# A change to a kernel

A Trainium2 kernel in raw Bass. Each change is traced through the code before it is run; then its result is given, and at the end why.

## The inputs

From the reference program:

~~~python
kernel_name = 'mk_xattn_seq_d4_seqx_r8_168a00'
~~~

The reference program's inputs, by name, type and shape:

~~~text
x: float32 [4, 256, 128]
ctx_1024: float32 [4, 256, 128]
pos_BxS2: int32 [4, 256]
L0_xattn_Wq: float32 [128, 128]
L0_xattn_bq: float32 [128]
L0_xattn_Wk: float32 [128, 128]
L0_xattn_Wv: float32 [128, 128]
L0_xattn_bv: float32 [128]
L0_xattn_Wo: float32 [128, 128]
L0_xattn_bo: float32 [128]
L1_xattn_attn_qkv_w: float32 [128, 384]
L1_xattn_attn_qkv_b: float32 [384]
L1_xattn_attn_proj_w: float32 [128, 128]
L1_xattn_attn_proj_b: float32 [128]
L1_xattn_crs_qkv_w: float32 [128, 384]
L1_xattn_crs_qkv_b: float32 [384]
L1_xattn_crs_proj_w: float32 [128, 128]
L1_xattn_crs_proj_b: float32 [128]
L1_xattn_mlp_fc1_w: float32 [128, 512]
L1_xattn_mlp_fc1_b: float32 [512]
L1_xattn_mlp_fc2_w: float32 [512, 128]
L1_xattn_mlp_fc2_b: float32 [128]
L1_xattn_ada_w: float32 [128, 1152]
L1_xattn_ada_b: float32 [1152]
L2_xattn_W_qkv: float32 [384, 128]
L2_xattn_b_qkv: float32 [384]
L2_xattn_W_o: float32 [128, 128]
L2_xattn_b_o: float32 [128]
L2_xattn_ln_gamma: float32 [128]
L2_xattn_ln_beta: float32 [128]
L3_xattn_Wq: float32 [128, 128]
L3_xattn_bq: float32 [128]
L3_xattn_Wk: float32 [128, 128]
L3_xattn_bk: float32 [128]
L3_xattn_Wv: float32 [128, 128]
L3_xattn_bv: float32 [128]
L3_xattn_Wo: float32 [128, 128]
L3_xattn_bo: float32 [128]
L3_xattn_ln_gamma: float32 [128]
L3_xattn_ln_beta: float32 [128]
~~~

## The kernel

This version passes the check below. Parts that the changes do not touch are left out, as marked.

~~~python
from contextlib import ExitStack
import numpy as np
import concourse.bass as bass
import concourse.mybir as mybir
F32 = mybir.dt.float32
BF16 = mybir.dt.bfloat16
I32 = mybir.dt.int32
ALU = mybir.AluOpType
ACT = mybir.ActivationFunctionType
AX = mybir.AxisListType
B, T, D = 4, 256, 128
H, DH = 16, 8
P = 128
NT = T // P
# ... lines 15 to 17 left out
UNITS = PHASES * B
MAX_POS = 512
POS_CHUNKS = MAX_POS // P
PARTS = 3
SLOTS = ((0, 2), (1, 1), (2, 0), (0, 1), (1, 0), (0, 0))
# ... lines 23 to 26 left out
STACK_BUFS = 3
BANK = 512
CHUNK = BANK
SMALL_BUFS, MAX_BUFS, SCORE_BUFS = 2, 2, 3
PROB_BUFS = 8
W_NAMES = ["q0", "q0r", "k0", "k0r", "v0", "o0",
# ... lines 33 to 36 left out
W_AT = {n: i for i, n in enumerate(W_NAMES)}
W_GROUPS = (("q0", "o0"), ("q1", "fc2d"), ("ada0", "ada8"), ("q3", "o4"))
V_NAMES = (["bq0", "bq0r", "bv0", "bq1", "bk1", "bv1", "bq2", "bk2", "bv2", "bq3", "bk3", "bv3",
            "bq4", "bk4", "bv4", "g4", "b4"] + [f"fc1_{i}" for i in range(4)] + [f"ada_{i}" for i in range(9)])
# ... lines 41 to 48 stand in the diff
    return PAIRS if halves(u // B) else 2 * PAIRS
def n_chunks(u):
    return PAIRS if halves(u // B) else H
def group_of_chunk(n):
    u = 0
    while n >= n_chunks(u):
# ... lines 55 to 60 stand in the diff
        self.free = dict(pe=0, act=0, dve=0, pool=0, dma=0)
    def run(self, engine, after, cost):
        self.free[engine] = max(self.free[engine], after) + cost
        return self.free[engine]
    def waits(self, st):
# ... lines 66 to 71 stand in the diff
            need += [("placed", "q", u), ("placed", "k", u)]
            if self.count["max"] >= MAX_BUFS:
# ... lines 74 to 99 left out
        elif kind in ("q", "k", "v"):
            if phase == 0 and kind != "v":
# ... lines 102 to 117 stand in the diff
            need.append(("silu",))
        elif kind == "unstack":
# ... lines 120 to 140 left out
        elif kind in ("fc1_lo", "fc1_hi"):
            need.append(("norm_t", u))
        elif kind == "fc2":
            need.append(("fc1_hi", u))
        elif kind == "x_t":
# ... lines 146 to 152 stand in the diff
            t = max(t, self.done[name])
        return t
    def append(self, st, t):
        kind, u = (st[1], st[2]) if st[0] == "small" else st[:2]
        phase = u // B
        done, run = self.done, self.run
        self.steps.append(st)
        short = halves(phase)
        if kind == "norm":
            t = run("dve", t, 550)
            done["norm", u, st[2]] = t
            if phase == 3 and st[2] == 0:
                t = run("dve", t, 1700)
                done["new_x", u] = t
                done["var", u, 1] = t
            return
# ... lines 169 to 175 stand in the diff
            pe *= 2
        t = run("pe", t, pe) + 180
        if st[0] in self.count:
# ... lines 179 to 194 left out
        elif kind in ("q", "k"):
            if phase == 0:
                t = run("dve", t, 720)
                full = run("dve", t, 400)
# ... lines 199 to 212 stand in the diff
        elif kind == "out_proj":
            t = run("dve", t, 350)
# ... lines 215 to 219 left out
        elif kind == "fc2":
            t = run("dve", t, 350)
            done["mlp_added", u] = run("dve", t, 350) + 150
# ... lines 223 to 232 stand in the diff
def make_schedule():
    units = range(UNITS)
    streams = [
        [s for u in units for s in [(k, u, i) for i in range(2) for k in ("rstd", "norm")] + [("small", "norm_t", u)]
# ... lines 237 to 251 stand in the diff
        for rank, (stream, i) in enumerate(zip(streams, at)):
            if i < len(stream):
# ... lines 254 to 264 left out
def build(nc, a):
    steps = make_schedule()
    order = {}
    seen = {}
    for st in steps:
        assert st not in order, st
        order[st] = seen.get(st[0], 0)
        seen[st[0]] = order[st] + 1
    def no(*step):
        return order[step]
    with ExitStack() as ctx:
        def sb(name, shape, dt=F32):
            return ctx.enter_context(nc.sbuf_tensor(name, shape, dt))
        def sem(name):
            return ctx.enter_context(nc.semaphore(name))
        w = sb("w", [P, len(W_NAMES), D])
        vec = sb("vec", [P, len(V_NAMES)])
        rows = sb("rows", [P, len(R_NAMES), D])
        const = sb("const", [P, C_COLS])
# ... lines 284 to 292 stand in the diff
        ctx_t = sb("ctx_t", [P, B, T])
        silu = sb("silu", [P, 4, 2 * B])
# ... lines 295 to 301 stand in the diff
        q_f = sb("q_f", [P, 2, 2, T])
        rope_a = sb("rope_a", [P, T])
        rope_b = sb("rope_b", [P, T])
        split_r = sb("split_r", [P, 2, T])
# ... lines 306 to 309 left out
        v_cols = sb("v_cols", [P, STACK_BUFS, NT, H, 32])
        neg_max = sb("neg_max", [P, 2, NT, 2, PAIRS])
# ... lines 312 to 320 stand in the diff
        heads_t = sb("heads_t", [P, T])
        base = sb("base", [P, 2, NT, D])
        base_mlp = sb("base_mlp", [P, 2, NT, D])
# ... lines 324 to 329 left out
        rstd = sb("rstd", [P, NT])
# ... lines 331 to 335 left out
        ps_smalls = [ctx.enter_context(nc.psum_tensor(f"ps_small{i}", [P, BANK], F32)) for i in range(SMALL_BUFS)]
        const_loaded = sem("const_loaded")
        w_loaded = [sem(f"w_loaded{i}") for i in range(len(W_GROUPS))]
# ... lines 339 to 341 left out
        rows_loaded = sem("rows_loaded")
        pos_loaded = sem("pos_loaded")
        q_placed = [sem(f"q_placed{i}") for i in range(STACK_BUFS)]
        k_placed = [sem(f"k_placed{i}") for i in range(STACK_BUFS)]
        max_placed = [sem(f"max_placed{i}") for i in range(STACK_BUFS)]
        out_stored = sem("out_stored")
        k_cleared = sem("k_cleared")
# ... lines 349 to 355 stand in the diff
        quant_abs = sem("quant_abs")
        quant_ready = sem("quant_ready")
        gate_bias_ready = sem("gate_bias_ready")
        small_ready = sem("small_ready")
        small_used = [sem(f"small_used{i}") for i in range(SMALL_BUFS)]
# ... lines 361 to 367 left out
        first_part = sem("first_part")
        roped = sem("roped")
        q_split = sem("q_split")
        k_split = sem("k_split")
        base_ready = sem("base_ready")
        base_mlp_ready = sem("base_mlp_ready")
# ... lines 374 to 376 left out
        rstd_ready = sem("rstd_ready")
        norm_ready = sem("norm_ready")
        dve_chain = sem("dve_chain")
        pool_chain = sem("pool_chain")
# ... lines 381 to 391 left out
        def used(n):
            return small_used[n % SMALL_BUFS], n // SMALL_BUFS + 1
# ... lines 394 to 400 stand in the diff
        def kv_source(u):
            return src_t if halves(u // B) else ctx_t
        def keys_tile(phase, s):
            return s if phase == 1 else 1 - s
        def part_views(kind, u):
            if kind == "q":
                return [(slice(0, P), [q_parts[:, u % 2, j, :] for j in range(PARTS)])]
            return [(slice(64 * par, 64 * par + 64), [k_parts[64 * par:64 * par + 64, u % 2, j, par, :] for j in range(PARTS)])
                    for par in range(2)]
# ... lines 410 to 415 stand in the diff
            return x_updated, u - B + 1
        @block.sync
        def _(sp):
            def load_w(g):
                lo, hi = W_AT[W_GROUPS[g][0]], W_AT[W_GROUPS[g][1]] + 1
                sp.dma_start(w[:, lo:hi, :], a["w"][:, lo * D:hi * D].rearrange("p (a b) -> p a b", b=D)
                             ).then_inc(w_loaded[g], 16)
            sp.dma_start(const[:, :], a["const"]).then_inc(const_loaded, 16)
            load_w(0)
            sp.dma_start(src_t[:, :, :], a["x_t"].rearrange("b c t -> c b t")).then_inc(src_loaded, 16)
            sp.dma_start(x[:, :, :, :].rearrange("p b n c -> p (b n) c"),
                         a["x"].rearrange("b (n p) c -> p (b n) c", p=P)).then_inc(x_loaded, 16)
            load_w(2)
# ... lines 429 to 440 stand in the diff
                            sp.dma_start(q_stack[r:r + SLOT_ROWS, buf, :, :], q_parts[:, u % 2, q_part, :]
                                         ).then_inc(q_placed[buf], 16)
                        else:
# ... lines 444 to 452 stand in the diff
                    b = st[2] % B
                    sp.wait_ge(*used(no(*st)))
                    sp.dma_start(a["out"][b].rearrange("(n p) c -> p n c", p=P), x[:, b, :, :]
                                 ).then_inc(out_stored, 16)
            sp.wait_ge(out_stored, 16 * B)
        @block.gpsimd
        def _(pool):
            chain = [0]
            def link(ins):
                chain[0] += 1
                ins.then_inc(pool_chain, 1)
                pool.wait_ge(pool_chain, chain[0])
# ... lines 465 to 470 left out
            def set_buffers(buf):
                r = slice(MAX_ROW, MAX_ROW + MAX_ROWS)
                r_even = slice(MAX_ROW, MAX_ROW + MAX_ROWS // 2)
                link(nc.gpsimd.memset(k_stack[r, buf, 1::2, :], 1.0))
                link(nc.gpsimd.memset(k_stack[r_even, buf, 1::2, :].bitcast(F32), 0.0))
                link(nc.gpsimd.memset(k_stack[r, buf, 0::2, :].bitcast(F32), 0.0))
                nc.gpsimd.memset(k_stack[r_even, buf, 0::2, :], 1.0).then_inc(ones_set, 1)
                pool.wait_ge(ones_set, buf + 1)
                link(nc.gpsimd.memset(v_cols[:, buf, :, :, :].rearrange("p n h c -> p (n h c)"), 0.0))
                for i in range(2):
                    v = v_cols[:, buf, :, :, :].rearrange("p n (g r) c -> p (n g) r c", g=2)[:, :, 4 * i:4 * i + 4, 16 * i + 8:16 * i + 16]
# ... lines 482 to 509 stand in the diff
                    if phase == 0 and b == 0:
                        pool.wait_ge(x_loaded, 16)
                        pool.wait_ge(rows_loaded, 16)
# ... lines 513 to 516 left out
                    if u >= 2:
# ... lines 518 to 542 stand in the diff
                return nc.tensor.matmul(out, lhs_t, rhs, start=start, stop=stop, **k)
            pe.wait_ge(const_loaded, 16)
            for st in steps:
                if st[0] == "max":
                    _, u, i = st
                    n = no(*st)
                    phase = u // B
                    buf = u % STACK_BUFS
                    if i == 0:
                        s_, n_ = until(q_placed, u)
                        pe.wait_ge(s_, 16 * len(SLOTS) * n_)
                        s_, n_ = until(k_placed, u)
# ... lines 555 to 627 left out
                elif st[0] == "small":
                    _, kind, u = st
                    n = no(*st)
                    phase, b = divmod(u, B)
                    if n >= SMALL_BUFS:
                        pe.wait_ge(*used(n - SMALL_BUFS))
# ... lines 634 to 648 stand in the diff
                        for i, k in enumerate((0, 1, 3, 4, 6, 7)):
                            last = mm(out[:, 2 * B * i:2 * B * (i + 1)], W(f"ada{k}"), silu[:, 3, :])
# ... lines 651 to 653 left out
                    elif kind == "gamma":
                        pe.wait_ge(quant_abs, 1)
# ... lines 656 to 709 left out
                            last = nc.tensor.transpose(out[:, qt * P:(qt + 1) * P], x[:, b, qt, :], ident)
# ... lines 711 to 718 stand in the diff
            act.wait_ge(ctx_loaded, 16)
            nc.scalar.activation(silu[:, 0, :].rearrange("p (b s) -> p b s", b=B), ctx_t[:, :, 0:2], ACT.Exp,
                                 scale=-1.0).then_inc(silu_exp, 1)
            act.wait_ge(rows_loaded, 32)
            for st in steps:
                if st[0] == "score":
                    _, u, c = st
                    n = no(*st)
                    act.wait_ge(scored, n + 1)
                    if n >= PROB_BUFS:
                        act.wait_ge(valued, no("value", *group_of_chunk(n - PROB_BUFS)) + 1)
                    nc.scalar.activation(probs[:, n % PROB_BUFS, :], ps_score[n % SCORE_BUFS][:, :], ACT.Exp, scale=SCALE
                                         ).then_inc(exped, 1)
                elif st[0] == "value" and st[2] == 3:
                    u = st[1]
                    act.wait_ge(valued, 4 * u + 4)
                    if u:
                        act.wait_ge(small_ready, no("small", "unstack", u - 1) + 1)
                    nc.scalar.activation(heads_raw[:, :], ps_heads[:, :], ACT.Copy).then_inc(heads_copied, 1)
                elif st[0] == "small":
                    _, kind, u = st
# ... lines 740 to 751 stand in the diff
                            act.wait_ge(k_cleared, 1)
                        f = q_f[:, u % 2, 0 if kind == "q" else 1, :]
                        if phase:
                            act.wait_ge(small_ready, n + 1)
                            nc.scalar.activation(f, ps_small[:, 0:T], ACT.Identity, bias=V(f"b{kind}{phase}"))
                            for half, part in part_views(kind, u):
                                last = nc.scalar.activation(part[0], ps_small[half, 0:T], ACT.Identity,
                                                            bias=V(f"b{kind}{phase}")[half, :])
                            last.then_inc(small_used[n % SMALL_BUFS], 1)
                        else:
                            act.wait_ge(roped, 2 * u + turn(kind, u))
# ... lines 763 to 795 left out
                    elif kind in ("fc1_lo", "fc1_hi"):
# ... lines 797 to 801 left out
                        last.then_inc(small_used[n % SMALL_BUFS], 1)
                    elif kind == "x_t":
                        act.wait_ge(small_ready, n + 1)
                        nc.scalar.activation(src_t[:, b, :], ps_small[:, 0:T], ACT.Copy).then_inc(small_used[n % SMALL_BUFS], 1)
        @block.vector
        def _(dve):
            chain = [0]
            def link(ins):
# ... lines 810 to 819 stand in the diff
                for qt in range(NT):
# ... lines 821 to 825 left out
                nc.vector.tensor_scalar(var_eps[:, :], mean_var[:, :, 1], eps, None, ALU.add).then_inc(var_ready, 1)
            def norm_apply(src):
                for qt in range(NT):
                    last = nc.vector.tensor_scalar(normed[:, qt, :], src[:, qt, :], mean_var[:, qt, 0:1],
# ... lines 830 to 861 stand in the diff
                link(nc.vector.reciprocal(quant_s[:, 0, :], quant_s[:, 2, :]))
# ... lines 863 to 870 left out
                nc.vector.tensor_tensor(wt, wt, quant[:, :, :], ALU.add).then_inc(quant_ready, 1)
            for st in steps:
                if st[0] == "max":
                    _, u, i = st
# ... lines 875 to 908 left out
                elif st[0] == "small":
                    _, kind, u = st
                    n = no(*st)
                    ps_small = ps_smalls[n % SMALL_BUFS]
                    phase, b = divmod(u, B)
                    if kind in ("q", "k") and phase == 0:
# ... lines 915 to 921 stand in the diff
                        if kind == "q":
                            if u == 0:
                                dve.wait_ge(rows_loaded, 32)
# ... lines 925 to 930 left out
                        last.then_inc(small_used[n % SMALL_BUFS], 1)
# ... lines 932 to 941 stand in the diff
                            last = nc.vector.tensor_scalar(mods[:, k, :], ps_small[:, 2 * B * k:2 * B * (k + 1)],
                                                           V(f"ada_{(0, 1, 3, 4, 6, 7)[k]}"), float(k % 2), ALU.add, ALU.add)
                        last.then_inc(small_used[n % SMALL_BUFS], 1)
# ... lines 945 to 951 stand in the diff
                        dve.wait_ge(*used(n))
                        quantise()
                    elif kind == "max_t":
                        dve.wait_ge(small_ready, n + 1)
                        if u >= 2:
                            s_, n_ = until(max_placed, u - 2)
                            dve.wait_ge(s_, 16 * n_)
                        nc.vector.tensor_copy(max_rows[:, u % 2, :], ps_small[:, :].bitcast(BF16)[0:32, 0:T]).then_inc(small_used[n % SMALL_BUFS], 1)
                    elif kind == "unstack":
                        dve.wait_ge(small_ready, n + 1)
# ... lines 962 to 1001 left out
def host_layout(inp):
    i = {k: np.asarray(v) for k, v in inp.items()}
    par, d, pair = np.meshgrid(np.arange(2), np.arange(DH), np.arange(PAIRS), indexing="ij")
    stack = (DH * (2 * pair + par) + d).ravel()
    rot = (DH * (2 * pair + par) + (d + DH // 2) % DH).ravel()
    g, j, ii, dd = np.meshgrid(np.arange(2), np.arange(4), np.arange(2), np.arange(DH), indexing="ij")
    headrow = (DH * (8 * g + 4 * ii + j) + dd).ravel()
    def col(wt, k):
        return wt[:, k * D:(k + 1) * D]
    w = {"q0": i["L0_xattn_Wq"].T[:, stack], "q0r": i["L0_xattn_Wq"].T[:, rot], "k0": i["L0_xattn_Wk"].T[:, stack],
         "k0r": i["L0_xattn_Wk"].T[:, rot], "v0": i["L0_xattn_Wv"].T, "o0": i["L0_xattn_Wo"].T[headrow]}
    v = {"bq0": i["L0_xattn_bq"][stack], "bq0r": i["L0_xattn_bq"][rot], "bv0": i["L0_xattn_bv"][headrow]}
    for p, n in ((1, "attn"), (2, "crs")):
        qkv, bias = i[f"L1_xattn_{n}_qkv_w"], i[f"L1_xattn_{n}_qkv_b"].reshape(3, D)
        w.update({f"q{p}": col(qkv, 0)[:, stack], f"k{p}": col(qkv, 1)[:, stack], f"v{p}": col(qkv, 2),
                  f"o{p}": i[f"L1_xattn_{n}_proj_w"][headrow]})
        v.update({f"bq{p}": bias[0][stack], f"bk{p}": bias[1][stack], f"bv{p}": bias[2][headrow]})
    for k in range(4):
        w[f"fc1{'abcd'[k]}"] = col(i["L1_xattn_mlp_fc1_w"], k)
        w[f"fc2{'abcd'[k]}"] = i["L1_xattn_mlp_fc2_w"][k * D:(k + 1) * D]
        v[f"fc1_{k}"] = i["L1_xattn_mlp_fc1_b"][k * D:(k + 1) * D]
    for k in range(9):
        w[f"ada{k}"] = col(i["L1_xattn_ada_w"], k)
        v[f"ada_{k}"] = i["L1_xattn_ada_b"][k * D:(k + 1) * D]
    qkv, bias = i["L2_xattn_W_qkv"].T, i["L2_xattn_b_qkv"].reshape(3, D)
    w.update({"q3": col(qkv, 0)[:, stack], "k3": col(qkv, 1)[:, stack], "v3": col(qkv, 2), "o3": i["L2_xattn_W_o"].T[headrow]})
    v.update({"bq3": bias[0][stack], "bk3": bias[1][stack], "bv3": bias[2][headrow]})
    w.update({"q4": i["L3_xattn_Wq"].T[:, stack], "k4": i["L3_xattn_Wk"].T[:, stack], "v4": i["L3_xattn_Wv"].T,
              "o4": i["L3_xattn_Wo"].T[headrow]})
    v.update({"bq4": i["L3_xattn_bq"][stack], "bk4": i["L3_xattn_bk"][stack], "bv4": i["L3_xattn_bv"][headrow],
              "g4": i["L3_xattn_ln_gamma"], "b4": i["L3_xattn_ln_beta"]})
    ada_b = i["L1_xattn_ada_b"].reshape(9, D)
    r = {"bo0": i["L0_xattn_bo"], "bo1": i["L1_xattn_attn_proj_b"], "bo2": i["L1_xattn_crs_proj_b"],
         "bfc2": i["L1_xattn_mlp_fc2_b"], "bo3": i["L2_xattn_b_o"], "g3": i["L2_xattn_ln_gamma"],
         "b3": i["L2_xattn_ln_beta"], "bo4": i["L3_xattn_bo"], "gate1": ada_b[2], "gate2": ada_b[5], "gate3": ada_b[8]}
    return {"x": i["x"], "x_t": np.ascontiguousarray(i["x"].transpose(0, 2, 1)),
            "ctx_t": np.ascontiguousarray(i["ctx_1024"].transpose(0, 2, 1)), "pos": i["pos_BxS2"],
            "w": np.concatenate([w[n] for n in W_NAMES], axis=1),
# ... lines 1040 to 1054 stand in the diff
    from concourse import mybir as _mybir
# ... lines 1056 to 1062 stand in the diff
    aps["out"] = nc.dram_tensor("out_0", (B, T, D), F32, kind="ExternalOutput").ap()
    build(nc, aps)
    r = _run(nc, [arrays], core_ids=[0])
    return r.results[0]["out_0"]
~~~

## The check

Each version is built for the chip and then run in the instruction-level simulator with its race detector on. The run must end, and the outputs must be finite and agree with the reference within bounds. A version can fail by a data race, a semaphore race, a deadlock, NaN or inf, wrong values, a read of memory that it has not written, or a refusal by the build. The simulator fills memory that was never written with NaN and refuses most reads of bytes that still belong to an earlier tile. The race detector takes semaphore waits and drains, with what follows from them, as order. Queue order serves between TensorE's matmuls and transposes, except in the row-tile case below; on another engine it does not order a compute instruction's write after an earlier compute instruction's read, whatever the distance. It also counts as data races, when nothing orders them, two engines on one PSUM bank and 32-partition quadrant, reads included; two matmuls from different row tiles of one tiling mode into one bank and quadrant; and two Pool instructions in which different Q7 cores both read or both write the same 16 partitions, the cores being counted from each operand's start partition. A wait on an engine's compute instruction covers its earlier compute instructions. Most reads of SBUF or PSUM bytes last written under another tensor's name are refused, padding included.

## Change 1, to the kernel above

~~~diff
--- before.py
+++ after.py
@@ -41,8 +41,10 @@
 V_AT = {n: i for i, n in enumerate(V_NAMES)}
 R_NAMES = ["bo0", "bo1", "bo2", "bfc2", "bo3", "g3", "b3", "bo4", "gate1", "gate2", "gate3"]
 R_AT = {n: i for i, n in enumerate(R_NAMES)}
-C_IDENT, C_IOTA, C_ROPE = 0, P, P + POS_CHUNKS
-C_COLS = C_ROPE + POS_CHUNKS * 2 * D
+C_IDENT, C_IOTA = 0, P
+C_COLS = P + POS_CHUNKS
+ROPE_ROWS = PARTS * DH
+ROPE_COLS = POS_CHUNKS * ROPE_ROWS + 2 * D
 def halves(phase):
     return phase in (1, 2)
 def n_banks(u):
@@ -55,6 +57,8 @@
         n -= n_chunks(u)
         u += 1
     return u, n * 4 // n_chunks(u)
+OFF_PE = {"rstd": None, "norm": None, "stack_max": None, "split_q": "pool", "split_k": "pool",
+          "stack_q": "dma", "stack_k": "dma"}
 class Plan:
     def __init__(self):
         self.steps, self.done, self.count = [], {}, {"small": 0, "max": 0, "score": 0}
@@ -66,6 +70,12 @@
         kind, u = (st[1], st[2]) if st[0] == "small" else st[:2]
         phase = u // B
         need = []
+        if kind in ("split_q", "split_k"):
+            return [("part", kind[-1], u)]
+        if kind == "stack_max":
+            return [("max_t", u)]
+        if kind in ("stack_q", "stack_k"):
+            return [("split" + kind[5:], u, kind == "stack_k")]
         if st[0] == "small" and self.count["small"] >= SMALL_BUFS:
             need.append(("bank", "small", self.count["small"] - SMALL_BUFS))
         if kind == "max":
@@ -102,16 +112,18 @@
                 need.append(("rope", u))
             if phase and (kind == "q" or halves(phase)):
                 need.append(("x_t" if (u - B) // B == 2 else "norm_t", u - B))
-            if u == B:
-                need.append(("loads",))
+            if u // B < 2:
+                need.append(("loads",) if phase else ("loads0",))
             if phase == 4:
                 need.append(("quant",))
             if kind != "v" and u >= 2:
                 need.append(("placed", kind, u - 2))
             if u >= STACK_BUFS:
                 need.append(("value", u - 3, 3) if kind == "v" else ("score", u - 3, n_chunks(u - 3) - 1))
+        elif kind == "pick":
+            need.append(("onehot", u))
         elif kind == "rope":
-            need += [("table",)] + [("k", u - 2)] * (u >= 2)
+            need.append(("pick", u // 2))
         elif kind == "gamma":
             need.append(("quant_abs",))
         elif kind in ("mod", "gate"):
@@ -146,7 +158,7 @@
             need.append(("mlp_added", u))
         return need
     def start(self, st):
-        t = 0 if st[0] in ("rstd", "norm") else self.free["pe"]
+        t = self.free.get(OFF_PE.get(st[0], "pe"), 0)
         for name in self.waits(st):
             if name not in self.done:
                 return None
@@ -169,7 +181,16 @@
         if kind == "rstd":
             done["rstd", u, st[2]] = run("pool", t, 700)
             return
-        pe = {"max": 216, "score": 260, "value": 510 if short else 1020, "q": 440, "k": 440, "v": 430, "rope": 2600,
+        if kind in ("split_q", "split_k"):
+            done[kind, u, st[2]] = run("pool", t, 2100)
+            return
+        if kind == "stack_max":
+            done["placed", "max", u] = run("dma", t, 650) + 2000
+            return
+        if kind in ("stack_q", "stack_k"):
+            done["placed", kind[-1], u] = run("dma", t, 6 * 650) + 2000
+            return
+        pe = {"max": 216, "score": 260, "value": 510 if short else 1020, "q": 440, "k": 440, "v": 430, "rope": 500, "pick": 900,
               "max_t": 60, "unstack": 250, "heads_t": 120, "norm_t": 120, "x_t": 120, "out_proj": 430, "fc1_lo": 860,
               "fc1_hi": 860, "fc2": 1720, "mod": 300, "gate": 640, "gamma": 100}[kind]
         if phase == 0 and kind in ("q", "k"):
@@ -199,14 +220,12 @@
                 part = run("act", full, 650)
             else:
                 t = part = run("act", t, 720 if kind == "q" else 1080)
-            t_split = run("pool", part, 2200 if kind == "q" else 4400)
-            done["placed", kind, u] = run("dma", t_split, 6 * 650) + 2000
+            done["part", kind, u] = part
             done[kind, u] = t
         elif kind == "v":
             done["v", u] = t = run("act", t, 350) + 100
         elif kind == "max_t":
             t = run("dve", t, 220)
-            done["placed", "max", u] = run("dma", t, 650) + 2000
             done["max_t", u] = t
         elif kind == "unstack":
             done["unstack", u] = t = run("dve", t, 800) + 100
@@ -223,10 +242,12 @@
         elif kind in ("gate", "mod", "gamma"):
             t = run("dve", t, 400)
             done[kind, u] = t
+            if kind == "gate":
+                run("pool", t, 950)
             if kind == "gamma":
                 done["quant",] = run("dve", t, 5000)
         else:
-            cost = {"heads_t": 370, "norm_t": 450, "x_t": 300, "fc1_lo": 1400, "fc1_hi": 1400, "rope": 480}[kind]
+            cost = {"heads_t": 370, "norm_t": 450, "x_t": 300, "fc1_lo": 1400, "fc1_hi": 1400, "rope": 480, "pick": 480}[kind]
             done[kind, u] = t = run("act", t, cost) + 150
         if st[0] in self.count:
             done["bank", st[0], n] = t
@@ -237,15 +258,20 @@
          if u // B < 4 and (s[0] == "small" or s[2] == 0 or u // B == 3)],
         [("small", k, u) for u in units for k in ("unstack", "heads_t", "out_proj")],
         [("small", k, u) for u in units if u // B == 2 for k in ("fc1_lo", "fc1_hi", "fc2", "x_t")],
+        [s for u in units for s in (("split_k", u, 0), ("split_k", u, 1), ("split_q", u, 0))],
+        [("stack_max", u, 0) for u in units],
+        [s for u in units for s in (("stack_k", u, 0), ("stack_q", u, 0))],
+        [("small", "max_t", u) for u in units],
         [("small", k, u) for u in units for k in ("k", "q", "v")],
-        [s for u in units for s in [("max", u, i) for i in range(n_banks(u))] + [("small", "max_t", u)]],
+        [("max", u, i) for u in units for i in range(n_banks(u))],
         [("value", u, k) for u in units for k in range(4)],
         [("score", u, c) for u in units for c in range(n_chunks(u))],
-        [("small", "rope", b) for b in range(B)],
+        [("small", *s) for i in range(B // 2) for s in (("pick", i), ("rope", 2 * i), ("rope", 2 * i + 1))],
         [("small", "mod", 0)] + [("small", "gate", i) for i in range(2 * B)] + [("small", "gamma", 0)],
     ]
     plan = Plan()
-    plan.done.update({("table",): 14000, ("silu",): 18000, ("loads",): 20000, ("quant_abs",): 40000})
+    plan.done.update({("onehot", 0): 7000, ("onehot", 1): 10000, ("silu",): 12000, ("loads",): 20000, ("quant_abs",): 30000,
+                      ("loads0",): 9500})
     at = [0] * len(streams)
     while True:
         ready = []
@@ -284,9 +310,12 @@
         ident = const[:, C_IDENT:C_IDENT + P]
         ident16 = sb("ident16", [P, P], BF16)
         mean_mat = sb("mean_mat", [P, P])
+        pos_i = sb("pos_i", [P, B * T], I32)
         pos_f = sb("pos_f", [P, B * T])
-        onehot = sb("onehot", [P, 2, POS_CHUNKS, T], BF16)
-        rope_parts = sb("rope_parts", [P, PARTS, POS_CHUNKS * 2 * D], BF16)
+        pos_neg = sb("pos_neg", [P, B * T])
+        onehot = sb("onehot", [P, POS_CHUNKS, B * T], BF16)
+        rope_table = sb("rope_table", [P, ROPE_COLS], BF16)
+        rope_picked = sb("rope_picked", [ROPE_ROWS, B // 2, 2 * T], BF16)
         rope_cs = sb("rope_cs", [P, B, 2 * T])
         x = sb("x", [P, B, NT, D])
         src_t = sb("src_t", [P, B, T])
@@ -295,7 +324,7 @@
         silu_rep = sb("silu_rep", [P, 2 * B, P])
         mods = sb("mods", [P, 6, 2 * B])
         gates = sb("gates", [P, 2 * B, 3, D])
-        gate_bias = sb("gate_bias", [P, 3, 2 * B, D])
+        gate_bias = sb("gate_bias", [P, 2 * B, 3, D])
         quant = sb("quant", [P, 4, D])
         quant2 = sb("quant2", [P, 4, D])
         quant_s = sb("quant_s", [P, 3, 4])
@@ -312,9 +341,6 @@
         max_parts = sb("max_parts", [P, 2, NT, 2, 2, PAIRS], BF16)
         max_rows = sb("max_rows", [32, 2, T], BF16)
         probs = sb("probs", [P, PROB_BUFS, CHUNK])
-        pos_i = probs[:, 0:2, :].rearrange("p a c -> p (a c)").bitcast(I32)
-        pos_neg = probs[:, 2:4, :].rearrange("p a c -> p (a c)")
-        rope_rest = probs[:, 4:6, :].rearrange("p a c -> p (a c)")
         heads_raw = sb("heads_raw", [P, BANK])
         inv_sum = sb("inv_sum", [P, 2 * H])
         heads = sb("heads", [P, NT, D])
@@ -349,7 +375,7 @@
         v_cleared = sem("v_cleared")
         ones_set = sem("ones_set")
         dve_const = sem("dve_const")
-        rope_split = sem("rope_split")
+        rope_loaded = sem("rope_loaded")
         onehot_ready = sem("onehot_ready")
         silu_exp = sem("silu_exp")
         silu_ready = sem("silu_ready")
@@ -394,7 +420,7 @@
         def operands(kind, u):
             if kind in ("q", "k", "v") and u >= B and (kind == "q" or halves(u // B)):
                 return [("x_t" if (u - B) // B == 2 else "norm_t", u - B)]
-            return {"heads_t": [("unstack", u)], "out_proj": [("heads_t", u)], "fc1_lo": [("norm_t", u)],
+            return {"rope": [("pick", u // 2)], "heads_t": [("unstack", u)], "out_proj": [("heads_t", u)], "fc1_lo": [("norm_t", u)],
                     "fc2": [("fc1_lo", u), ("fc1_hi", u)]}.get(kind, [])
         def until(seq, u):
             return seq[u % STACK_BUFS], u // STACK_BUFS + 1
@@ -410,6 +436,8 @@
         def turn(kind, u):
             other = "k" if kind == "q" else "q"
             return 1 if no("small", kind, u) < no("small", other, u) else 2
+        def split_done(kind, u):
+            return (q_split, u + 1) if kind == "q" else (k_split, 2 * (u + 1))
         def new_x(u):
             if u // B in (0, 4):
                 return used(no("small", "out_proj", u))
@@ -429,12 +457,12 @@
             load_w(1)
             load_w(3)
             for st in steps:
-                if st[0] == "small" and st[1] in ("q", "k"):
-                    _, kind, u = st
+                if st[0] in ("stack_q", "stack_k"):
+                    kind, u = st[0][-1], st[1]
                     buf = u % STACK_BUFS
                     if u >= STACK_BUFS:
                         sp.wait_ge(scored, chunks_until(u - STACK_BUFS))
-                    sp.wait_ge(q_split if kind == "q" else k_split, u + 1)
+                    sp.wait_ge(*split_done(kind, u))
                     for slot, (q_part, k_part) in enumerate(SLOTS):
                         r = SLOT_ROWS * slot
                         if kind == "q":
@@ -444,9 +472,9 @@
                             sp.dma_start(k_stack[r:r + SLOT_ROWS, buf, :, :].rearrange("p h t -> p (h t)"),
                                          k_parts[:, u % 2, k_part, :, :].rearrange("p a t -> p (a t)")
                                          ).then_inc(k_placed[buf], 16)
-                if st[0] == "small" and st[1] == "max_t":
-                    u = st[2]
-                    sp.wait_ge(*used(no(*st)))
+                if st[0] == "stack_max":
+                    u = st[1]
+                    sp.wait_ge(*used(no("small", "max_t", u)))
                     sp.dma_start(q_stack[MAX_ROW:MAX_ROW + MAX_ROWS, u % STACK_BUFS, :, :], max_rows[:, u % 2, :]
                                  ).then_inc(max_placed[u % STACK_BUFS], 16)
                 if st[0] == "small" and st[1] == "out_proj" and st[2] // B == PHASES - 1:
@@ -482,28 +510,35 @@
                     last = nc.gpsimd.memset(v, 1.0)
                 last.then_inc(v_cleared, 1)
                 pool.wait_ge(v_cleared, buf + 1)
+            for buf in range(STACK_BUFS):
+                set_buffers(buf)
             for st in steps:
-                if st[0] == "small" and st[1] in ("q", "k"):
-                    _, kind, u = st
-                    if kind == "k" and u < STACK_BUFS:
-                        set_buffers(u)
+                if st[0] in ("split_q", "split_k"):
+                    kind, u, half = st[0][-1], st[1], st[2]
                     which = 0 if kind == "q" else 1
-                    if u // B:
-                        pool.wait_ge(*used(no(*st)))
-                    else:
-                        pool.wait_ge(first_part, 2 * u + turn(kind, u))
-                    if u >= 2:
-                        s_, n_ = until(q_placed if kind == "q" else k_placed, u - 2)
-                        pool.wait_ge(s_, 16 * len(SLOTS) * n_)
-                    for half, part in part_views(kind, u):
-                        full, rest = q_f[half, u % 2, which, :], split_r[half, which, :]
-                        link(nc.gpsimd.tensor_tensor(rest, full, part[0], ALU.subtract))
-                        link(nc.gpsimd.tensor_tensor(part[1], full, part[0], ALU.subtract))
-                        last = nc.gpsimd.tensor_tensor(part[2], rest, part[1], ALU.subtract)
-                        if kind == "k" and half.start == 0:
-                            link(last)
-                    last.then_inc(q_split if kind == "q" else k_split, 1)
-                    pool.wait_ge(q_split if kind == "q" else k_split, u + 1)
+                    if half == 0:
+                        if u // B:
+                            pool.wait_ge(*used(no("small", kind, u)))
+                        else:
+                            pool.wait_ge(first_part, 2 * u + turn(kind, u))
+                        if u >= 2:
+                            s_, n_ = until(q_placed if kind == "q" else k_placed, u - 2)
+                            pool.wait_ge(s_, 16 * len(SLOTS) * n_)
+                    lines, part = part_views(kind, u)[half]
+                    full, rest = q_f[lines, u % 2, which, :], split_r[lines, which, :]
+                    link(nc.gpsimd.tensor_tensor(rest, full, part[0], ALU.subtract))
+                    link(nc.gpsimd.tensor_tensor(part[1], full, part[0], ALU.subtract))
+                    done = split_done(kind, u)
+                    nc.gpsimd.tensor_tensor(part[2], rest, part[1], ALU.subtract).then_inc(done[0], 1)
+                    pool.wait_ge(done[0], done[1] - (kind == "k" and half == 0))
+                if st[:2] == ("small", "gate"):
+                    i = st[2]
+                    pool.wait_ge(*used(no(*st)))
+                    if i == 0:
+                        pool.wait_ge(rows_loaded, 32)
+                    nc.gpsimd.tensor_tensor(gate_bias[:, i, :, :], gates[:, i, :, :],
+                                            rows[:, R_AT["bo1"]:R_AT["bfc2"] + 1, :], ALU.mult).then_inc(gate_bias_ready, 1)
+                    pool.wait_ge(gate_bias_ready, i + 1)
                 if st[0] == "score" and st[2] == 0:
                     u = st[1]
                     phase, b = divmod(u, B)
@@ -518,25 +553,25 @@
                         pool.wait_ge(*new_x(u - 2))
                     if phase in (1, 2):
                         if u == B:
-                            pool.wait_ge(*used(no("small", "gate", 2 * B - 1)))
-                            for g in range(3):
-                                bias = rows[:, R_AT[("bo1", "bo2", "bfc2")[g]], :].unsqueeze(1).broadcast_to([P, 2 * B, D])
-                                link(nc.gpsimd.tensor_tensor(gate_bias[:, g, :, :], gates[:, :, g, :], bias, ALU.mult))
-                        add = gate_bias[:, phase - 1, 2 * b:2 * b + 2, :]
+                            pool.wait_ge(gate_bias_ready, 2 * B)
+                        add = gate_bias[:, 2 * b:2 * b + 2, phase - 1, :]
                     else:
                         add = row2({0: "bo0", 3: "bo3", 4: "bo4"}[phase])
                     nc.gpsimd.tensor_tensor(base[:, u % 2, :, :], x[:, b, :, :], add, ALU.add).then_inc(base_ready, 1)
+                    pool.wait_ge(base_ready, u + 1)
                 if st[0] == "rstd":
                     pool.wait_ge(var_ready, no(*st) + 1)
                     nc.gpsimd.tensor_tensor(rstd[:, :], var_eps[:, :], minus_half[:, :], ALU.pow).then_inc(rstd_ready, 1)
+                    pool.wait_ge(rstd_ready, no(*st) + 1)
                 if st[0] == "small" and st[1] == "norm_t" and st[2] // B == 2:
                     u = st[2]
                     b = u % B
                     pool.wait_ge(*new_x(u))
                     if b >= 2:
                         pool.wait_ge(mlp_added, b - 1)
-                    nc.gpsimd.tensor_tensor(base_mlp[:, b % 2, :, :], x[:, b, :, :], gate_bias[:, 2, 2 * b:2 * b + 2, :],
+                    nc.gpsimd.tensor_tensor(base_mlp[:, b % 2, :, :], x[:, b, :, :], gate_bias[:, 2 * b:2 * b + 2, 2, :],
                                             ALU.add).then_inc(base_mlp_ready, 1)
+                    pool.wait_ge(base_mlp_ready, b + 1)
         @block.tensor
         def _(pe):
             def mm(out, lhs_t, rhs, start=True, stop=True, **k):
@@ -634,15 +669,17 @@
                     out = ps_small = ps_smalls[n % SMALL_BUFS]
                     for before in operands(kind, u):
                         pe.wait_ge(*used(no("small", *before)))
-                    if kind == "rope":
-                        pe.wait_ge(rope_split, 1)
+                    if kind == "pick":
+                        pe.wait_ge(rope_loaded, 16)
                         pe.wait_ge(onehot_ready, u + 1)
-                        tab = rope_parts[:, :, :].rearrange("p j (c f r) -> p j c f r", c=POS_CHUNKS, f=2)
+                        for c in range(POS_CHUNKS):
+                            last = mm(out[0:ROPE_ROWS, :], rope_table[:, c * ROPE_ROWS:(c + 1) * ROPE_ROWS],
+                                      onehot[:, c, 2 * u * T:2 * (u + 1) * T], start=(c == 0), stop=(c == POS_CHUNKS - 1))
+                    elif kind == "rope":
                         for f in range(2):
-                            for c in range(POS_CHUNKS):
-                                for j in range(PARTS):
-                                    last = mm(out[:, f * T:(f + 1) * T], tab[:, j, c, f, :], onehot[:, u % 2, c, :],
-                                              start=(c == 0 and j == 0), stop=(c == POS_CHUNKS - 1 and j == PARTS - 1))
+                            at = POS_CHUNKS * ROPE_ROWS + f * D
+                            last = mm(out[:, f * T:(f + 1) * T], rope_table[0:ROPE_ROWS, at:at + D],
+                                      rope_picked[:, u // 2, u % 2 * T:(u % 2 + 1) * T])
                     elif kind == "mod":
                         pe.wait_ge(w_loaded[2], 16)
                         pe.wait_ge(silu_ready, 2)
@@ -711,8 +748,9 @@
                     last.then_inc(small_ready, 1)
         @block.scalar
         def _(act):
+            act.dma_start(pos_i[:, :], a["pos"].rearrange("b t -> (b t)").partition_broadcast(P)).then_inc(pos_loaded, 16)
+            act.dma_start(rope_table[:, :], a["rope"].bitcast(BF16)).then_inc(rope_loaded, 16)
             act.dma_start(vec[:, :], a["vec"]).then_inc(rows_loaded, 16)
-            act.dma_start(pos_i, a["pos"].rearrange("b t -> (b t)").partition_broadcast(P)).then_inc(pos_loaded, 16)
             act.dma_start(ctx_t[:, :, :], a["ctx_t"].rearrange("b c t -> c b t")).then_inc(ctx_loaded, 16)
             act.dma_start(rows[:, :, :].rearrange("p r c -> p (r c)"), a["rows"].partition_broadcast(P)
                           ).then_inc(rows_loaded, 16)
@@ -740,12 +778,16 @@
                     n = no(*st)
                     ps_small = ps_smalls[n % SMALL_BUFS]
                     phase, b = divmod(u, B)
-                    if kind == "rope":
+                    if kind == "pick":
+                        act.wait_ge(small_ready, n + 1)
+                        nc.scalar.activation(rope_picked[:, u, :], ps_small[0:ROPE_ROWS, :], ACT.Copy
+                                             ).then_inc(small_used[n % SMALL_BUFS], 1)
+                    elif kind == "rope":
                         act.wait_ge(small_ready, n + 1)
                         nc.scalar.activation(rope_cs[:, u, :], ps_small[:, :], ACT.Copy).then_inc(small_used[n % SMALL_BUFS], 1)
                     elif kind in ("q", "k"):
                         if u >= 2:
-                            act.wait_ge(q_split if kind == "q" else k_split, u - 1)
+                            act.wait_ge(*split_done(kind, u - 2))
                             s_, n_ = until(q_placed if kind == "q" else k_placed, u - 2)
                             act.wait_ge(s_, 16 * len(SLOTS) * n_)
                         if kind == "k" and u == 0:
@@ -810,10 +852,14 @@
                 chain[0] += 1
                 ins.then_inc(dve_chain, 1)
                 dve.wait_ge(dve_chain, chain[0])
-            def place_onehot(b):
-                pf = pos_f[:, b * T:(b + 1) * T]
+            def place_onehot(i):
+                cols = slice(2 * i * T, 2 * (i + 1) * T)
+                link(nc.vector.tensor_copy(pos_f[:, cols], pos_i[:, cols]))
+                link(nc.vector.tensor_scalar(pos_neg[:, cols], pos_f[:, cols], 0.0, float(MAX_POS), ALU.is_lt, ALU.mult))
+                link(nc.vector.tensor_tensor(pos_f[:, cols], pos_f[:, cols], pos_neg[:, cols], ALU.add))
+                link(nc.vector.tensor_scalar(pos_f[:, cols], pos_f[:, cols], 0.0, float(MAX_POS - 1), ALU.max, ALU.min))
                 for c in range(POS_CHUNKS):
-                    last = nc.vector.tensor_scalar(onehot[:, b % 2, c, :], pf, const[:, C_IOTA + c:C_IOTA + c + 1],
+                    last = nc.vector.tensor_scalar(onehot[:, c, cols], pos_f[:, cols], const[:, C_IOTA + c:C_IOTA + c + 1],
                                                    None, ALU.is_equal)
                 last.then_inc(onehot_ready, 1)
             def norm_stats(src, eps):
@@ -830,32 +876,18 @@
                                                    rstd[:, qt:qt + 1], ALU.subtract, ALU.mult)
                 return last
             dve.wait_ge(const_loaded, 16)
-            tab = const[:, C_ROPE:C_COLS]
-            link(nc.vector.tensor_copy(rope_parts[:, 0, :], tab))
-            link(nc.vector.tensor_tensor(rope_rest, tab, rope_parts[:, 0, :], ALU.subtract))
-            link(nc.vector.tensor_copy(rope_parts[:, 1, :], rope_rest))
-            nc.vector.tensor_tensor(rope_parts[:, 2, :], rope_rest, rope_parts[:, 1, :], ALU.subtract
-                                    ).then_inc(rope_split, 1)
             dve.wait_ge(pos_loaded, 16)
-            link(nc.vector.tensor_copy(pos_f[:, :], pos_i))
-            link(nc.vector.tensor_scalar(pos_neg, pos_f[:, :], 0.0, float(MAX_POS), ALU.is_lt, ALU.mult))
-            link(nc.vector.tensor_tensor(pos_f[:, :], pos_f[:, :], pos_neg, ALU.add))
-            link(nc.vector.tensor_scalar(pos_f[:, :], pos_f[:, :], 0.0, float(MAX_POS - 1), ALU.max, ALU.min))
             place_onehot(0)
-            place_onehot(1)
             nc.vector.tensor_copy(ident16[:, :], ident).then_inc(dve_const, 1)
             nc.vector.memset(mean_mat[:, :], 1.0 / (D * D)).then_inc(dve_const, 1)
-            def setup_rest():
-                dve.wait_ge(silu_exp, 1)
-                link(nc.vector.tensor_scalar(silu[:, 1, :], silu[:, 0, :], 1.0, None, ALU.add))
-                link(nc.vector.reciprocal(silu[:, 2, :], silu[:, 1, :]))
-                link(nc.vector.tensor_tensor(silu[:, 3, :].rearrange("p (b s) -> p b s", b=B), ctx_t[:, :, 0:2],
-                                             silu[:, 2, :].rearrange("p (b s) -> p b s", b=B), ALU.mult))
-                nc.vector.tensor_copy(silu_rep[:, :, :], silu[:, 3, :].unsqueeze(2).broadcast_to([P, 2 * B, P])
-                                      ).then_inc(silu_ready, 2)
-                dve.wait_ge(w_loaded[3], 16)
-                nc.vector.tensor_reduce(quant_s[:, 0, :], w[:, W_AT["q4"]:W_AT["o4"] + 1, :], AX.X, ALU.add,
-                                        apply_absolute_value=True).then_inc(quant_abs, 1)
+            place_onehot(1)
+            dve.wait_ge(silu_exp, 1)
+            link(nc.vector.tensor_scalar(silu[:, 1, :], silu[:, 0, :], 1.0, None, ALU.add))
+            link(nc.vector.reciprocal(silu[:, 2, :], silu[:, 1, :]))
+            link(nc.vector.tensor_tensor(silu[:, 3, :].rearrange("p (b s) -> p b s", b=B), ctx_t[:, :, 0:2],
+                                         silu[:, 2, :].rearrange("p (b s) -> p b s", b=B), ALU.mult))
+            nc.vector.tensor_copy(silu_rep[:, :, :], silu[:, 3, :].unsqueeze(2).broadcast_to([P, 2 * B, P])
+                                  ).then_inc(silu_ready, 2)
             def quantise():
                 wt = w[:, W_AT["q4"]:W_AT["o4"] + 1, :]
                 link(nc.vector.tensor_scalar(quant_s[:, 2, :], quant_s[:, 1, :], 1e-5, None, ALU.add))
@@ -915,7 +947,7 @@
                         dve.wait_ge(small_ready, n + 1)
                         dve.wait_ge(*used(no("small", "rope", u)))
                         if u >= 2:
-                            dve.wait_ge(q_split if kind == "q" else k_split, u - 1)
+                            dve.wait_ge(*split_done(kind, u - 2))
                         if 2 * u + turn(kind, u) > 1:
                             dve.wait_ge(roped, 2 * u + turn(kind, u) - 1)
                         cos, sin = rope_cs[:, u, 0:T], rope_cs[:, u, T:2 * T]
@@ -932,10 +964,6 @@
                         dve.wait_ge(*used(n))
                         nc.vector.tensor_tensor(q_f[:, u % 2, 0 if kind == "q" else 1, :], rope_a[:, :], rope_b[:, :],
                                                 ALU.add).then_inc(roped, 1)
-                        if kind == "k" and u + 2 < B:
-                            place_onehot(u + 2)
-                        if kind == "k" and u == 1:
-                            setup_rest()
                     elif kind == "mod":
                         dve.wait_ge(small_ready, n + 1)
                         for k in range(6):
@@ -945,7 +973,12 @@
                     elif kind == "gate":
                         dve.wait_ge(small_ready, n + 1)
                         nc.vector.tensor_tensor(gates[:, u, :, :], ps_small[:, 0:3 * D].rearrange("p (a b) -> p a b", a=3),
-                                                rows[:, R_AT["gate1"]:R_AT["gate3"] + 1, :], ALU.add).then_inc(small_used[n % SMALL_BUFS], 1)
+                                                rows[:, R_AT["gate1"]:R_AT["gate3"] + 1, :], ALU.add
+                                                ).then_inc(small_used[n % SMALL_BUFS], 1)
+                        if u == 2 * B - 1:
+                            dve.wait_ge(w_loaded[3], 16)
+                            nc.vector.tensor_reduce(quant_s[:, 0, :], w[:, W_AT["q4"]:W_AT["o4"] + 1, :], AX.X, ALU.add,
+                                                    apply_absolute_value=True).then_inc(quant_abs, 1)
                     elif kind == "gamma":
                         dve.wait_ge(small_ready, n + 1)
                         nc.vector.tensor_copy(quant_s[:, 1, :], ps_small[:, 0:4]).then_inc(small_used[n % SMALL_BUFS], 1)
@@ -1040,15 +1073,25 @@
             "vec": np.stack([v[n] for n in V_NAMES], axis=1),
             "rows": np.concatenate([r[n] for n in R_NAMES])}
 def constants():
+    iota = np.arange(MAX_POS, dtype=np.float32).reshape(POS_CHUNKS, P).T
     inv_freq = 1.0 / 10000.0 ** (np.arange(0, DH, 2, dtype=np.float32) / DH)
     freqs = np.arange(MAX_POS, dtype=np.float32)[:, None] * inv_freq[None, :]
-    emb = np.concatenate([freqs, freqs], axis=-1)
-    cos, sin = np.cos(emb), np.sin(emb)
-    sin[:, :DH // 2] = -sin[:, :DH // 2]
+    rest = np.concatenate([np.cos(freqs), np.sin(freqs)], axis=-1).astype(np.float32)
+    table = []
+    for _ in range(PARTS):
+        bits = rest.view(np.uint32) & np.uint32(0xFFFF0000)
+        table.append((bits >> 16).astype(np.uint16))
+        rest = rest - bits.view(np.float32)
+    table = np.concatenate(table, axis=1).reshape(POS_CHUNKS, P, ROPE_ROWS).transpose(1, 0, 2).reshape(P, -1)
     d = np.tile(np.repeat(np.arange(DH), PAIRS), 2)
-    tab = np.stack([cos[:, d], sin[:, d]], axis=1).reshape(POS_CHUNKS, P, 2 * D).transpose(1, 0, 2).reshape(P, -1)
-    iota = np.arange(MAX_POS, dtype=np.float32).reshape(POS_CHUNKS, P).T
-    return np.concatenate([np.eye(P, dtype=np.float32), iota, tab.astype(np.float32)], axis=1).astype(np.float32)
+    spread = np.zeros((P, 2, D), np.float32)
+    for r in range(ROPE_ROWS):
+        v = r % DH
+        spread[r, v // (DH // 2), :] = d % (DH // 2) == v % (DH // 2)
+    spread[:, 1, :] *= np.where(d < DH // 2, -1.0, 1.0)[None, :]
+    spread = (spread.reshape(P, 2 * D).view(np.uint32) >> 16).astype(np.uint16)
+    return {"const": np.concatenate([np.eye(P, dtype=np.float32), iota], axis=1),
+            "rope": np.concatenate([table, spread], axis=1)}
 def kernel(**inputs):
     import numpy as _np
     import concourse.bacc as _bacc
@@ -1056,7 +1099,7 @@
     from concourse.bass_utils import run_bass_kernel_spmd as _run
     nc = _bacc.Bacc("TRN2", target_bir_lowering=False, num_devices=1)
     arrays, aps = {}, {}
-    for name, v in {**host_layout(inputs), "const": constants()}.items():
+    for name, v in {**host_layout(inputs), **constants()}.items():
         v = _np.ascontiguousarray(v)
         arrays[f"in_{name}"] = v
         aps[name] = nc.dram_tensor(f"in_{name}", v.shape, _mybir.dt.from_np(v.dtype), kind="ExternalInput").ap()
~~~

### Trace

1. Hunks in order.
- Constants: `C_COLS` shrinks to 132; `ROPE_ROWS` = 24; `ROPE_COLS` = 4·24 + 256 = 352.
- Planner: `OFF_PE`, `waits`, `start`, `append`, streams. New steps are `split_q/k`, `stack_q/k`, `stack_max` and `pick`.
- Buffers: `pos_i`, `pos_neg`, `rope_table`, `rope_picked` are new. `onehot` becomes [P,4,1024]; `rope_parts` and the views on `probs` go. `gate_bias` is reordered to [P,8,3,128].
- Semaphores: `rope_split` becomes `rope_loaded`. `split_done` counts `k_split` by twos.
- SP: DMAs move to the `stack_*` steps.
- Pool: all `set_buffers` first, split by half, gate bias per gate, end waits.
- PE and ACT: `pick` and a short `rope`; two early ACT DMAs.
- DVE: one-hots and silu first; the `quant_abs` reduction follows the last gate.
- Host: truncated table parts and a spread matrix.

2. Host table. Does the split lose bits? Each pass keeps `bits & 0xFFFF0000` and subtracts exactly, so three bf16 parts carry the 24-bit significand. Column r = 8·part + v, with v 0..3 cosine and 4..7 sine. `spread[r, v // 4, :] = d % 4 == v % 4` selects the cosine or sine at the matching frequency, and columns of dims below 4 get −1 in the sine plane. For r = 13, v = 5: sine, frequency 1, part 1. That agrees with the old `concatenate([freqs, freqs])` and sign flip. ±1 and 0 are exact in bf16, and the `>> 16` views run on contiguous arrays. The widths 96 + 256 = 352 match `rope_table`.

3. `pick`, u = 0 and 1. lhsT `rope_table[:, 24c:24c+24]` is [128,24] and rhs `onehot[:, c, 512u:512u+512]` is [128,512], both bf16. The output is [24,512] fp32, exactly one bank, with start at c = 0 and stop at c = 3. Each column has one 1 among 512 positions, so each sum is one bf16 part and the ACT copy to bf16 `rope_picked` is exact. Only partitions 0:24 are read back, the ones written.

4. `rope`, u = 0, 1, 3. `rope_picked[:, u//2, (u%2)*256:...]` takes cells (0,0), (0,256), (1,256); `at` = 96 or 224. Could the second start, at f = 1, spoil f = 0? The Trainium skill (PSUM) says a first matmul clears bits over the bank, not data; f = 0 is one complete matmul and is not added to again. Both have K = 24 from partition 0, so one row tile. The write of `rope_picked` is ordered by `operands`: `"rope": [("pick", u // 2)]` leads to `pe.wait_ge(*used(...))`. `rope_table` is covered by `rope_loaded` 16 on the earlier pick in the PE queue.

5. One-hots. `pos_i` arrives by DMA with `pos_loaded` 16, waited before `place_onehot(0)`. The four steps before the `is_equal` writes are each inside `link`; the four `is_equal` writes end in one increment, which covers the earlier ones. Call 0 uses columns 0:512 and call 1 uses 512:1024, so no column is rewritten. PE waits `onehot_ready` u+1, that is 1 then 2. No reuse remains, so dropping the old wait on k u−2 is sound. `probs` no longer holds any setup data.

6. Split counts. For k, half 0 brings `k_split` to 2u+1 and waits `done[1] - True` = 2u+1; half 1 brings and waits 2u+2. At u = 0: 1, 2; u = 7: 15, 16; u = 19: 39, 40. For q the step increments once to u+1. SP waits 2(u+1) or u+1. ACT and DVE wait `split_done(kind, u - 2)`, 2(u−1) for k, hence both halves of the previous user of `u % 2`. Half 1 has no source wait of its own, but half 0 precedes it on Pool and already waited for `used` or `first_part`, which ACT raises after both halves. `split_r` and the parts are ordered by `link` and the end wait.

7. Does Pool let two Q7 cores meet on 16 partitions? Half 1 starts at partition 64. Every newly adjacent group now ends in a wait: the split, `gate_bias_ready` i+1, `base_ready` u+1, `rstd_ready`, `base_mlp_ready` b+1. `set_buffers` ends with `v_cleared` buf+1. That closes it.

8. Planner names. `"split" + kind[5:]` gives `split_q` or `split_k`; the key's True/False equals 1/0, matching `done[kind, u, st[2]]`. `stack_max` needs `("max_t", u)`, which is still set. `part` is set for q and k. `OFF_PE` mapping to None makes `free.get(None, 0)` zero, as before for rstd and norm.

9. Do in-order engines wait on later steps? SP at `stack_k` u ≥ 3 waits for scores of u−3; k u already needs that score in the planner. Pool's split u waits for the DMAs of u−2; k or q u needs `placed` u−2, set only by the stack step. `max_rows` reuse waits `max_placed` of u−2: `stack_max` u−2 is ready as soon as its `max_t` is, long before two units later. The exact planner guard stands in lines left out. `q_stack` max rows: `stack_max` u follows `stack_q` u, which waited for scores of u−3.

10. Gate bias. Gate i on Pool reads `gates[:, i]` after `used`, and three rows bo1, bo2, bfc2 after `rows_loaded` 32; shapes are [P,3,128] on all three operands. Readers take `[:, 2b:2b+2, phase-1, :]`, [P,2,128], and index 2 for the MLP: the same elements as before.

11. Can `pool.wait_ge(gate_bias_ready, 2 * B)` at score (4,0) block Pool against itself? It would if gate 7's step came later. Score (4,0) follows 64 phase-0 score chunks in one stream, whose exps alone take tens of microseconds on ACT. Gates are ready from 12000 ns and PE is idle between score buffers, so eight gates fit first. The selection rule and score's own waits are left out, so this rests on estimated times and remains the one loose point. Whether the left-out lines touch `gate_bias_ready` is not visible; no printed old line increments it.

12. Rows and `rows_loaded`. Pool's 16 at score (0,0) could be met by `vec` alone. By then Pool has waited `first_part`, which follows DVE's and ACT's wait for 32, so `rows` is ordered. DVE's gate and mod read `rows` and `vec`: earlier ACT pick and rope copies come after ACT's 32, and PE's bank wait on those carries the order to `small_ready`.

13. `quant_abs`. Gate 7 on DVE waits `w_loaded[3]` and reduces; gamma follows it in the same stream and PE waits `quant_abs` 1, so there is no cycle. The silu block waits only on ACT's Exp, which precedes any DVE dependence.

14. Space: about +18.7 KiB added against −14 KiB of removed or shortened buffers (old onehot 4, `rope_parts` 6, rope columns of const 4); the total cannot be formed, and PSUM is unchanged. New DMAs copy without a cast, uint16 bitcast to bf16.

15. Weighing: no certain fault was found. The riskiest new access is the half-wise split, closed by `pool.wait_ge(done[0], done[1] - (kind == "k" and half == 0))` and the other end waits on Pool listed in step 7, with SP's wait on the full count. The remaining risk is step order, chiefly the gates before score (4,0), which would show as a deadlock. The forecast is a pass.

Verdict before the run: it passes the check (chance of passing: 82 in 100).

### Result

The version passed the check.

## Why change 1 passed

A near version failed with a data race:

~~~text
RaceCondition: Serialization hazard (Pool instruction with Q7 core 4 reading SBUF partitions 64-79 then Pool instruction with Q7 core 0 reading SBUF partitions 64-79): the earlier instruction is Pool instruction #50 and engine Pool is only synchronized with Pool instructions through #42 when the current instruction issues; two Q7 cores both reading, or both writing, the same 16 SBUF partitions at the same time can corrupt data and hang the Pool engine (seen on trn2 hardware). Make the Pool engine wait for the earlier instruction's completion before it issues the current one.
Earlier instruction:
[cut]
~~~

From that version to this one:

~~~diff
--- before.py
+++ after.py
@@ -539,4 +539,5 @@
                     nc.gpsimd.tensor_tensor(gate_bias[:, i, :, :], gates[:, i, :, :],
                                             rows[:, R_AT["bo1"]:R_AT["bfc2"] + 1, :], ALU.mult).then_inc(gate_bias_ready, 1)
+                    pool.wait_ge(gate_bias_ready, i + 1)
                 if st[0] == "score" and st[2] == 0:
                     u = st[1]
@@ -558,7 +559,9 @@
                         add = row2({0: "bo0", 3: "bo3", 4: "bo4"}[phase])
                     nc.gpsimd.tensor_tensor(base[:, u % 2, :, :], x[:, b, :, :], add, ALU.add).then_inc(base_ready, 1)
+                    pool.wait_ge(base_ready, u + 1)
                 if st[0] == "rstd":
                     pool.wait_ge(var_ready, no(*st) + 1)
                     nc.gpsimd.tensor_tensor(rstd[:, :], var_eps[:, :], minus_half[:, :], ALU.pow).then_inc(rstd_ready, 1)
+                    pool.wait_ge(rstd_ready, no(*st) + 1)
                 if st[0] == "small" and st[1] == "norm_t" and st[2] // B == 2:
                     u = st[2]
@@ -569,4 +572,5 @@
                     nc.gpsimd.tensor_tensor(base_mlp[:, b % 2, :, :], x[:, b, :, :], gate_bias[:, 2 * b:2 * b + 2, 2, :],
                                             ALU.add).then_inc(base_mlp_ready, 1)
+                    pool.wait_ge(base_mlp_ready, b + 1)
         @block.tensor
         def _(pe):
~~~

The riskiest effect of the change is on Pool. `part_views` puts the second k half at partition 64, where Q7 core 0 reads 64-79. A Pool instruction over all 128 partitions has core 4 reading them. The message gives the rule: two cores both reading, or both writing, the same 16 partitions need a wait on the earlier instruction.

Before the change, one k step ran both halves, and half 0, starting at partition 0, came first. Its `link` waits covered earlier Pool work before half 1 issued. Now `("split_k", u, 0)` and `("split_k", u, 1)` are separate steps, so a gate product, `base`, `rstd` or `base_mlp` may fall between them, and half 1 no longer has that cover.

The lines that keep it right are `pool.wait_ge(gate_bias_ready, i + 1)`, `pool.wait_ge(base_ready, u + 1)`, `pool.wait_ge(rstd_ready, no(*st) + 1)` and `pool.wait_ge(base_mlp_ready, b + 1)`. The near version lacked exactly these four, and its message shows core 4 then core 0 reading 64-79, with Pool synchronized only through #42 when #50 was the earlier instruction. The pair is cut: the later one is likely a `split_k` half 1, the earlier likely one of the four unwaited kinds.

On a chip. No chip run of this version is shown, and a pass in the simulator leaves that open.

The trace in hindsight. Step 7 decided it: it asked whether two cores meet on 16 partitions, noted the half starting at partition 64, and listed all four waits that the near version lacked. It did not spell out that a step can fall between the two halves. Step 11's doubt about a deadlock at `pool.wait_ge(gate_bias_ready, 2 * B)` is settled by the pass for this schedule; it had rested on planner times and left-out selection code. Step 9's planner guard and step 6's `first_part` increment also stood in left-out lines. Step 14 formed no space total; the build settles that it fits.

To carry over. When a Pool step is split so that an instruction starting at partition 64 becomes a step of its own, check that every full-partition Pool instruction that can now precede it is waited for on Pool before it issues.
